# A change to a kernel

A Trainium2 kernel in raw Bass. Each change is traced through the code before it is run; then its result is given, and at the end why.

## The inputs

The reference program's inputs, by name, type and shape:

~~~text
x: float32 [4, 256, 128]
ctx_1024: float32 [4, 512, 128]
mask_Bx1xSxS2_ik1: int32 [4, 1, 256, 512]
L0_xattn_W_out: float32 [128, 128]
L0_xattn_b_out: float32 [128]
L0_ffn_gate_w: float32 [8, 128]
L0_ffn_gate_bias: float32 [8]
L0_ffn_w1: float32 [8, 256, 128]
L0_ffn_w2: float32 [8, 128, 256]
L0_ffn_w3: float32 [8, 256, 128]
L0_ffn_sw1: float32 [256, 128]
L0_ffn_sw2: float32 [128, 256]
L0_ffn_sw3: float32 [256, 128]
~~~

## The kernel

This version passes the check below. Parts that the changes do not touch are left out, as marked.

~~~python
from contextlib import ExitStack
import numpy as np
import concourse.bass as bass
from concourse import mybir
F32 = mybir.dt.float32
BF16 = mybir.dt.bfloat16
I32 = mybir.dt.int32
U32 = mybir.dt.uint32
F32R = mybir.dt.float32r
ALU = mybir.AluOpType
ACT = mybir.ActivationFunctionType
AX = mybir.AxisListType
P = 128
B, SQ, D, SK = 4, 256, 128, 512
HEADS, DH = 16, 8
GH = 4
GROUPS = HEADS // GH
STEPS = B * GROUPS
KT = SK // P
QT = SQ // P
TOK = B * SQ
TT = TOK // P
E, INTER, TOPK = 8, 256, 2
MT = INTER // P
HALF = 512
NHALF = TOK // HALF
HT = HALF // P
EPS = 1e-5
MASKED = -99957650920014020608.0
SCALE = 1.0 / float(np.sqrt(DH))
LOWEST = -3.0e38
MINUS_ONES = 0xBF80BF80
K_PARTS = [0, 0, 0, 1, 1, 2]
Q_PARTS = [0, 1, 2, 0, 1, 0]
SLOTS = len(K_PARTS)
SHIFT_ROW = 64
SUM_ROW = DH
C_ID, C_MEAN, C_ONE, C_LT = 0, P, 2 * P, 3 * P
C_W = 3 * P + E * E
EARLY = 4
UNITS = [(e, h) for h in range(NHALF) for e in range(EARLY)] + [(e, h) for e in range(EARLY, E + 1) for h in range(NHALF)]
LAG = 2
W_SLOTS = 5
def routed(v):
    return sum(e > 0 for e, _ in UNITS[:v])
def split_behind(v):
    e = W_SLOTS + (v - EARLY - 2) // 2
    return e if v > EARLY and (v - EARLY) % 2 == 0 and e <= E else None
def last_unit(e):
    return max(v for v, (f, _) in enumerate(UNITS) if f == e)
def build(nc, xT, ctxT, ctx, mask, wo, bo, gateT, gbias, ffn, cst, outT, comb):
    with ExitStack() as st:
        def sb(name, shape, dt=F32):
            return st.enter_context(nc.sbuf_tensor(name, shape, dt))
        def sem(name):
            return st.enter_context(nc.semaphore(name))
        def sems(name, n=2):
            return [sem(f"{name}{i}") for i in range(n)]
# ... lines 59 to 85 left out
        prob = [sb(f"prob{i}", [P, KT, GH, SQ]) for i in range(2)]
# ... lines 87 to 110 left out
        w_raw = [sb(f"w_raw{i}", [P, 3 * INTER]) for i in range(2)]
        w_p = [[sb(f"w_p{i}_{r}", [P, 3 * INTER], F32R)[:] for r in range(2)] for i in range(W_SLOTS - 2)]
        words = k_st[0][:].rearrange("p h k -> p (h k)").bitcast(F32R)
        w_p += [[words[:, 3 * INTER * (2 * i + r):3 * INTER * (2 * i + r + 1)] for r in range(2)] for i in range(2)]
        g_p = [[sb(f"g_p{i}_{r}", [P, MT, HALF], F32R) for r in range(2)] for i in range(2)]
        def reuse(i):
            return prob[0][:, i].rearrange("p j q -> p (j q)")
        sil = [reuse(0), reuse(1)]
        gat = [reuse(2), reuse(3)]
        cb = [prob[1][:, i, 0:HALF // SQ].rearrange("p j q -> p (j q)") for i in range(3)]
        ps = st.enter_context(nc.psum_tensor("ps", [P, 8, 512], F32))
        MAXB, PVB, MISC = 4, 6, 7
        H3 = [2, 4]
        def H1(v):
            return 0 if v else MAXB
        YB = 6
        cst_in, x0_in, x_in, k0_in, k_in, v_in, m0_in, m_in, wo_in, gate_in = [
            sem(n) for n in "cst_in x0_in x_in k0_in k_in v_in m0_in m_in wo_in gate_in".split()]
        k_stacked, q_stacked, shift_in = sems("k_stacked"), sems("q_stacked"), sems("shift_in")
# ... lines 130 to 138 left out
        rstd_ok, diag_ok, norm_ok = sems("rstd_ok"), sems("diag_ok"), sems("norm_ok")
        xh_ok, xl_ok = sem("xh_ok"), sem("xl_ok")
        lg_ok, r_chain, ex_in, ex_ok, cw_ok, cwT_ok = (
            sem("lg_ok"), sem("r_chain"), sem("ex_in"), sem("ex_ok"), sem("cw_ok"), sem("cwT_ok"))
        comb_out = sem("comb_out")
        cb_in = sems("cb_in", 3)
        w_in = sems("w_in")
        wh_ok, wl_ok = sem("wh_ok"), sem("wl_ok")
        h1_ok, h3_ok, sil_ok, scaled_ok = sem("h1_ok"), sem("h3_ok"), sem("sil_ok"), sem("scaled_ok")
        gat_ok, gh_ok, gl_ok, y_ok, ot_ok, out_done = (
            sem("gat_ok"), sem("gh_ok"), sem("gl_ok"), sem("y_ok"), sem("ot_ok"), sem("out_done"))
        def misc_ops(n, u, place):
            b, g = divmod(n, GROUPS)
            at = (g, u, place)
            ops = []
            if (u, place) == (1, "a") and n + 1 < STEPS:
                ops.append(("shift", n + 1))
            if b + 1 < B:
                ops += {(0, 0, "b"): [("mean1", b + 1)], (0, 2, "a"): [("var1", b + 1)],
                        (0, 3, "b"): [("bc1", b + 1)]}.get(at, [])
            if b:
                ops += {(1, 0, "a"): [("oT", b - 1)], (1, 0, "b"): [("wout", b - 1)], (1, 2, "a"): [("mean2", b - 1)],
                        (1, 3, "a"): [("var2", b - 1)], (2, 0, "b"): [("bc2", b - 1)],
                        (2, 2, "a"): [("gate", b - 1)]}.get(at, [])
            if (n, u, place) == CWT0:
                ops.append(("cwT", 0))
            return ops
        ROUTE0 = (GROUPS * 3 + 2, 0)
        CWT0 = (GROUPS * 3 + 3, 0, "b")
        VALUES_AT = {0: (0, 1), 1: (2, 3)}
        TURN_AT = 3
        SPLIT_AT = [(6, 2), (7, 0), (14, 0), (14, 2), (15, 0)]
        misc_all = [("mean1", 0), ("var1", 0), ("bc1", 0), ("shift", 0)]
        for n in range(STEPS):
            for u in range(KT):
                misc_all += misc_ops(n, u, "a") + misc_ops(n, u, "b")
        misc_all += [(w, B - 1) for w in ("oT", "wout", "mean2", "var2", "bc2", "gate")] + [("cwT", 1)]
        misc_at = {op: i for i, op in enumerate(misc_all)}
        block = st.enter_context(nc.Block())
        @block.sync
        def _(sp):
            sp.dma_start(xt[:, 0:SQ], xT[:, 0:SQ]).then_inc(x0_in, 16)
            sp.dma_start(cs[:], cst).then_inc(cst_in, 16)
            sp.dma_start(mask_i[:, 0:QT, :], mask[0:SQ].rearrange("(t p) k -> p t k", p=P)).then_inc(m0_in, 16)
            def stack(b):
                i = b % 2
                if b >= 2:
                    sp.wait_ge(scored, KT * GROUPS * (b - 1))
                else:
                    sp.wait_ge(stack_zero[i], 2)
                sp.wait_ge(kp_ok, b + 1)
                for s, part in enumerate(K_PARTS):
                    sp.dma_start(k_st[i][DH * s:DH * s + DH, :, :], k_part[:, part, :]).then_inc(k_stacked[i], 16)
                sp.wait_ge(qp_ok, b + 1)
                for s, part in enumerate(Q_PARTS):
                    sp.dma_start(q_st[i][DH * s:DH * s + DH, :, :], q_part[:, part, :]).then_inc(q_stacked[i], 16)
# ... lines 195 to 207 left out
            def load_w(e):
                sp.wait_ge(wl_ok, e - 1)
                sp.dma_start(w_raw[e % 2][:], ffn[e]).then_inc(w_in[e % 2], 16)
            def load_cb(v):
                e, h = UNITS[v]
                k = routed(v)
                if k >= 3:
                    sp.wait_ge(scaled_ok, k - 2)
                sp.dma_start(cb[k % 3], comb[e - 1:e, HALF * h:HALF * (h + 1)].broadcast_to([P, HALF])
                             ).then_inc(cb_in[k % 3], 16)
            def store_comb(h):
                sp.wait_ge(cwT_ok, h + 1)
                sp.dma_start(comb[:, HALF * h:HALF * (h + 1)].rearrange("e (t p) -> e t p", p=P), cwT[:]
                             ).then_inc(comb_out, 16)
                sp.wait_ge(comb_out, 16 * (h + 1))
# ... lines 223 to 239 left out
        def _(act):
            act.dma_start(kT[:, 0, :], ctxT[0]).then_inc(k0_in, 16)
            def square(i, b):
                act.wait_ge(dif_ok[i], b + 1)
                nc.scalar.activation(sq[i][:], dif[i][:], ACT.Square).then_inc(sq_ok[i], 1)
            square(0, 0)
            for first in (x0_in, cst_in, k0_in, m0_in):
                act.wait_ge(first, 16)
            act.dma_start(vN[:], ctx.rearrange("(t p) d -> p t d", p=P)).then_inc(v_in, 16)
            act.dma_start(kT[:, 1:, :], ctxT[1:].rearrange("b d k -> d b k")).then_inc(k_in, 16)
            act.dma_start(wo_sb[:], wo).then_inc(wo_in, 16)
            act.dma_start(bo_sb[:], bo).then_inc(wo_in, 16)
            act.dma_start(gate_sb[:], gateT).then_inc(gate_in, 16)
            act.dma_start(gb_sb[:], gbias.broadcast_to([P, E])).then_inc(gate_in, 16)
            def shift_row(n):
                b, g = divmod(n, GROUPS)
                act.wait_ge(misc_written, misc_at["shift", n] + 1)
                if n >= 2:
                    act.wait_ge(shift_in[n % 2], 16 * (n // 2))
                nc.scalar.copy(s_row[:, n % 2, :], ps[0:3 * GH, MISC, 0:SQ // 2].bitcast(BF16)).then_inc(srow_ok, 1)
                act.wait_ge(srow_ok, n + 1)
                if g == 0 and b >= 2:
                    act.wait_ge(scored, KT * GROUPS * (b - 1))
                if n == 0:
                    act.wait_ge(stack_zero[0], 2)
                if n == GROUPS:
                    act.wait_ge(stack_zero[1], 2)
                act.dma_start(q_st[b % 2][SHIFT_ROW:SHIFT_ROW + 3, GH * g:GH * g + GH, :], s_row[:, n % 2, :]
                              ).then_inc(shift_in[n % 2], 16)
            def pv_copy(n):
                act.wait_ge(pv_ok, n + 1)
                if n:
                    act.wait_ge(pvt_ok, n)
                nc.scalar.copy(pv_sb[:], ps[:, PVB, 0:SQ]).then_inc(pv_copied, 1)
            def oT_copy(b):
                act.wait_ge(misc_written, misc_at["oT", b] + 1)
                nc.scalar.copy(oT[:], ps[:, MISC, 0:SQ]).then_inc(oT_ok, 1)
            def cwT_copy(h):
                act.wait_ge(misc_written, misc_at["cwT", h] + 1)
                if h:
                    act.wait_ge(comb_out, 16 * h)
                nc.scalar.copy(cwT[:], ps[0:E * HT, MISC, 0:P]).then_inc(cwT_ok, 1)
            def route_exp(h):
                act.wait_ge(ex_in, h + 1)
                nc.scalar.activation(ex[:], ex[:], ACT.Exp).then_inc(ex_ok, 1)
            def x_high(b):
                act.wait_ge(norm_ok[1], b + 1)
                c = slice(SQ * b, SQ * (b + 1))
                nc.scalar.copy(xn2_p[0][:, c], xn2[:, c]).then_inc(xh_ok, 1)
            def w_high(e):
                act.wait_ge(w_in[e % 2], 16 * (e // 2 + 1))
                if e == 3:
                    act.wait_ge(scored, KT * GROUPS * (B - 1))
                if e >= W_SLOTS:
                    act.wait_ge(y_ok, last_unit(e - W_SLOTS) + 1)
                nc.scalar.copy(w_p[e % W_SLOTS][0], w_raw[e % 2][:]).then_inc(wh_ok, 1)
            def misc_use(what, i):
                if what == "shift":
                    shift_row(i)
                if what == "mean1":
                    square(0, i)
                if what == "mean2":
                    square(1, i)
                if what == "oT":
                    oT_copy(i)
                if what == "cwT":
                    cwT_copy(i)
            shift_row(0)
            for n in range(STEPS):
                for u in range(KT):
                    act.wait_ge(scored, KT * n + u + 1)
                    if n >= 2 and u == 0:
                        act.wait_ge(pv_ok, n - 1)
                    bank = 2 * (u % 2)
                    nc.scalar.activation(prob[n % 2][:, u].rearrange("p j q -> p (j q)"),
                                         ps[:, bank:bank + 2, :].rearrange("p a q -> p (a q)"),
                                         ACT.Exp, scale=SCALE).then_inc(exp_ok, 1)
# ... lines 317 to 326 left out
            def silu(v):
                act.wait_ge(h1_ok, v + 1)
                if v >= 2:
                    act.wait_ge(gat_ok, v - 1)
                nc.scalar.activation(sil[v % 2], ps[:, H1(v):H1(v) + MT, :].rearrange("p m t -> p (m t)"),
                                     ACT.Silu).then_inc(sil_ok, 1)
            def gate_high(v):
                act.wait_ge(gat_ok, v + 1)
                if v >= 2:
                    act.wait_ge(y_ok, v - 1)
                nc.scalar.copy(g_p[v % 2][0][:].rearrange("p m t -> p (m t)"), gat[v % 2]).then_inc(gh_ok, 1)
            pv_copy(STEPS - 1)
            silu(0)
            oT_copy(B - 1)
            silu(1)
            square(1, B - 1)
            gate_high(0)
            silu(2)
            x_high(B - 1)
            route_exp(1)
            gate_high(1)
            silu(3)
            gate_high(2)
            cwT_copy(1)
            silu(4)
            gate_high(3)
            for v in range(5, len(UNITS)):
                silu(v)
                gate_high(v - 1)
                if split_behind(v):
                    w_high(split_behind(v))
            gate_high(len(UNITS) - 1)
        @block.gpsimd
        def _(pool):
            G = nc.gpsimd
            G.memset(mhalf[:], -0.5).then_inc(v_zero, 1)
            G.memset(k_st[0][:].bitcast(U32), 0).then_inc(stack_zero[0], 1)
            pool.wait_ge(stack_zero[0], 2)
            G.memset(k_st[0][SHIFT_ROW:SHIFT_ROW + 3, :, :].bitcast(U32), MINUS_ONES).then_inc(ones_ok[0], 1)
            pool.wait_ge(ones_ok[0], 1)
            pool.wait_ge(v_zero, 1)
            def power(i, b):
                pool.wait_ge(var_ok[i], b + 1)
                G.tensor_tensor(rstd[i][:], vareps[i][:], mhalf[:], ALU.pow).then_inc(rstd_ok[i], 1)
            def split_q(b):
                pool.wait_ge(norm_ok[0], b + 1)
                pool.wait_ge(q_stacked[(b - 1) % 2], 16 * SLOTS * ((b - 1) // 2 + 1))
                G.tensor_copy(q_part[:, 0, :], qn[:]).then_inc(qp_chain, 1)
                pool.wait_ge(qp_chain, 3 * b + 1)
                G.tensor_tensor(q_rest[:], qn[:], q_part[:, 0, :], ALU.subtract).then_inc(qp_chain, 1)
                pool.wait_ge(qp_chain, 3 * b + 2)
                G.tensor_copy(q_part[:, 1, :], q_rest[:]).then_inc(qp_chain, 1)
                pool.wait_ge(qp_chain, 3 * b + 3)
                G.tensor_tensor(q_part[:, 2, :], q_rest[:], q_part[:, 1, :], ALU.subtract).then_inc(qp_ok, 1)
            def split_k(b):
                if b == 1:
                    pool.wait_ge(k_in, 16)
                pool.wait_ge(k_stacked[(b - 1) % 2], 16 * SLOTS * ((b - 1) // 2 + 1))
                G.tensor_copy(k_part[:, 0, :], kT[:, b, :]).then_inc(kp_chain, 1)
                pool.wait_ge(kp_chain, 3 * b + 1)
                G.tensor_tensor(k_rest[:], kT[:, b, :], k_part[:, 0, :], ALU.subtract).then_inc(kp_chain, 1)
                pool.wait_ge(kp_chain, 3 * b + 2)
                G.tensor_copy(k_part[:, 1, :], k_rest[:]).then_inc(kp_chain, 1)
                pool.wait_ge(kp_chain, 3 * b + 3)
                G.tensor_tensor(k_part[:, 2, :], k_rest[:], k_part[:, 1, :], ALU.subtract).then_inc(kp_ok, 1)
            def shift_parts(n):
                i = n % 2
                pool.wait_ge(max_taken, QT * GH * (n + 1))
                if n >= 2:
                    pool.wait_ge(srow_ok, n - 1)
                G.tensor_copy(s_part[:, i, :, 0, :], rmax[:, i]).then_inc(sp_chain, 1)
                pool.wait_ge(sp_chain, 3 * n + 1)
                G.tensor_tensor(s_rest[:], rmax[:, i], s_part[:, i, :, 0, :], ALU.subtract).then_inc(sp_chain, 1)
                pool.wait_ge(sp_chain, 3 * n + 2)
                G.tensor_copy(s_part[:, i, :, 1, :], s_rest[:]).then_inc(sp_chain, 1)
                pool.wait_ge(sp_chain, 3 * n + 3)
                G.tensor_tensor(s_part[:, i, :, 2, :], s_rest[:], s_part[:, i, :, 1, :],
                                ALU.subtract).then_inc(sp_ok, 1)
            def place_v(n):
                b, g = divmod(n, GROUPS)
                if n >= GROUPS:
                    pool.wait_ge(pv_ok, n - GROUPS + 1)
                G.tensor_copy(
                    v_st[:, g, :, :, 0:DH],
                    vN[:, KT * b:KT * b + KT, GH * DH * g:GH * DH * (g + 1)].rearrange("p t (j d) -> p t j d", d=DH)
                ).then_inc(v_placed, 1)
            def split_x(b):
                pool.wait_ge(norm_ok[1], b + 1)
                c = slice(SQ * b, SQ * (b + 1))
                G.tensor_copy(xn2_p[0][:, c], xn2[:, c]).then_inc(xh_ok, 1)
                pool.wait_ge(xh_ok, b + 1)
                G.tensor_tensor(xn2_p[1][:, c], xn2[:, c], xn2_p[0][:, c].bitcast(F32), ALU.subtract).then_inc(xl_ok, 1)
            def w_low(e):
                pool.wait_ge(wh_ok, e + 1)
                i = e % W_SLOTS
                G.tensor_tensor(w_p[i][1], w_raw[e % 2][:], w_p[i][0].bitcast(F32), ALU.subtract).then_inc(wl_ok, 1)
            power(0, 0)
            G.memset(v_st[:], 0.0).then_inc(v_zero, 1)
            pool.wait_ge(v_zero, 2)
            G.memset(v_st[:, :, :, :, SUM_ROW:SUM_ROW + 1], 1.0).then_inc(v_zero, 1)
            G.memset(k_st[1][:].bitcast(U32), 0).then_inc(stack_zero[1], 1)
            pool.wait_ge(stack_zero[1], 2)
            G.memset(k_st[1][SHIFT_ROW:SHIFT_ROW + 3, :, :].bitcast(U32), MINUS_ONES).then_inc(ones_ok[1], 1)
            pool.wait_ge(ones_ok[1], 1)
            pool.wait_ge(v_zero, 3)
            shift_parts(0)
            pool.wait_ge(v_in, 16)
            for n in range(GROUPS):
                place_v(n)
            split_k(1)
            shift_parts(1)
            for n in range(STEPS):
                b, g = divmod(n, GROUPS)
                for u in range(KT):
                    for what, i in misc_ops(n, u, "a"):
                        if what == "var1":
                            power(0, i)
                        if what == "var2":
                            power(1, i)
                    if u == 3 and n + 2 < STEPS:
                        shift_parts(n + 2)
                    for what, i in misc_ops(n, u, "b"):
                        if what == "bc1":
                            split_q(i)
                        if what == "bc2":
                            split_x(i)
                    if u == 2 and n and n + GROUPS - 1 < STEPS:
                        place_v(n + GROUPS - 1)
                    if g == 3 and u == 3 and b + 2 < B:
                        split_k(b + 2)
                    if (n, u) in SPLIT_AT:
                        w_low(SPLIT_AT.index((n, u)))
            def scale(v):
                k = routed(v)
                pool.wait_ge(cb_in[k % 3], 16 * (k // 3 + 1))
                pool.wait_ge(sil_ok, v + 1)
                s = sil[v % 2].rearrange("p (m t) -> p m t", m=MT)
                G.tensor_tensor(s, s, cb[k % 3].unsqueeze(1).broadcast_to([P, MT, HALF]), ALU.mult
                                ).then_inc(scaled_ok, 1)
            scale(1)
            power(1, B - 1)
            scale(2)
            scale(3)
            for v in range(EARLY + 1, len(UNITS)):
                scale(v)
                if split_behind(v):
                    w_low(split_behind(v))
        @block.vector
        def _(dve):
            V = nc.vector
            def norm_dif(i, b):
                src = (xt, x1)[i]
                dve.wait_ge(misc_written, misc_at[f"mean{i + 1}", b] + 1)
                if i == 1:
                    dve.wait_ge(x1_ok, b + 1)
                V.tensor_tensor(dif[i][:], src[:, SQ * b:SQ * (b + 1)], ps[:, MISC, 0:SQ],
                                ALU.subtract).then_inc(dif_ok[i], 1)
            def norm_var(i, b):
                dve.wait_ge(misc_written, misc_at[f"var{i + 1}", b] + 1)
                V.tensor_scalar(vareps[i][:], ps[:, MISC, 0:QT], EPS, None, ALU.add).then_inc(var_ok[i], 1)
            def norm_diag(i, b):
                dve.wait_ge(rstd_ok[i], b + 1)
                for t in range(QT):
                    ins = V.tensor_scalar(diag[i][:, t, :], ident, rstd[i][:, t:t + 1], None, ALU.mult)
                ins.then_inc(diag_ok[i], 1)
            def norm_out(i, b):
                dve.wait_ge(misc_written, misc_at[f"bc{i + 1}", b] + 1)
                if i == 0 and b:
                    dve.wait_ge(qp_ok, b)
                out = (qn[:], xn2[:, SQ * b:SQ * (b + 1)])[i]
                V.tensor_tensor(out, dif[i][:], ps[:, MISC, 0:SQ], ALU.mult).then_inc(norm_ok[i], 1)
            def masks(b):
                dve.wait_ge((m0_in, m_in)[b % 2], 16 * (b // 2 + 1))
                i = b % 2
                V.tensor_scalar(mask_b[:, QT * b:QT * (b + 1), :], mask_i[:, QT * i:QT * (i + 1), :], 0.0, MASKED,
                                ALU.is_equal, ALU.mult).then_inc(mask_ok, 1)
            def row_max(n, j, tiles=range(QT)):
                b = n // GROUPS
                if n >= 2 and j == 0 and tiles[0] == 0:
                    dve.wait_ge(sp_ok, n - 1)
                for t in tiles:
                    dve.wait_ge(max_scored, QT * (GH * n + j) + t + 1)
                    V.tensor_tensor_reduce(out=junk[:, t, :], in0=ps[:, MAXB + t, :], in1=mask_b[:, QT * b + t, :],
                                           scale=1.0, scalar=LOWEST, op0=ALU.add, op1=ALU.max,
                                           accum_out=rmax[:, n % 2, t, j:j + 1]).then_inc(max_taken, 1)
            def normalize(n):
                b, g = divmod(n, GROUPS)
                dve.wait_ge(pvt_ok, n + 1)
                o = ps[:, PVB, SQ:2 * SQ].rearrange("p (t j d) -> p t j d", t=QT, j=GH)
                V.reciprocal(rsum[:], o[:, :, :, SUM_ROW]).then_inc(rsum_ok, 1)
                dve.wait_ge(rsum_ok, n + 1)
                if g == 0 and b:
                    dve.wait_ge(misc_written, misc_at["oT", b - 1] + 1)
                V.tensor_tensor(o_nat[:, :, GH * g:GH * (g + 1), :], o[:, :, :, 0:DH],
                                rsum[:].unsqueeze(3).broadcast_to([P, QT, GH, DH]), ALU.mult).then_inc(on_ok, 1)
            def residual(b):
                dve.wait_ge(misc_written, misc_at["wout", b] + 1)
                if b == 0:
                    dve.wait_ge(wo_in, 32)
                V.scalar_tensor_tensor(out=x1[:, SQ * b:SQ * (b + 1)], in0=ps[:, MISC, 0:SQ], scalar=bo_sb[:, 0:1],
                                       in1=xt[:, SQ * b:SQ * (b + 1)], op0=ALU.add, op1=ALU.add).then_inc(x1_ok, 1)
            def gate_copy(b):
                dve.wait_ge(misc_written, misc_at["gate", b] + 1)
                V.tensor_copy(lg[:, QT * b:QT * (b + 1), :],
                              ps[:, MISC, 0:QT * E].rearrange("p (t e) -> p t e", e=E)).then_inc(lg_ok, 1)
            def misc_use(what, i):
                if what in ("mean1", "mean2"):
                    norm_dif(int(what[-1]) - 1, i)
                if what in ("var1", "var2"):
                    norm_var(int(what[-1]) - 1, i)
                if what in ("bc1", "bc2"):
                    norm_out(int(what[-1]) - 1, i)
                if what == "wout":
                    residual(i)
                if what == "gate":
                    gate_copy(i)
            def split(part, rest, src, chain, done):
                V.tensor_copy(part[:, 0, :], src).then_inc(chain, 1)
                dve.wait_ge(chain, 1)
                V.tensor_tensor(rest[:], src, part[:, 0, :], ALU.subtract).then_inc(chain, 1)
                dve.wait_ge(chain, 2)
                V.tensor_copy(part[:, 1, :], rest[:]).then_inc(chain, 1)
                dve.wait_ge(chain, 3)
                V.tensor_tensor(part[:, 2, :], rest[:], part[:, 1, :], ALU.subtract).then_inc(done, 1)
            steps = [0]
            def link(ins):
                steps[0] += 1
                ins.then_inc(r_chain, 1)
                dve.wait_ge(r_chain, steps[0])
            def route_scores(h):
                dve.wait_ge(lg_ok, 2 * (h + 1))
                l = lg[:, HT * h:HT * (h + 1), :]
                link(V.tensor_reduce(r1[:], l, AX.X, ALU.max))
                V.tensor_tensor(ex[:], l, r1[:].unsqueeze(2).broadcast_to([P, HT, E]), ALU.subtract).then_inc(ex_in, 1)
            def route_weights(h):
                dve.wait_ge(ex_ok, h + 1)
                if h == 0:
                    dve.wait_ge(gate_in, 32)
                link(V.tensor_reduce(r1[:], ex[:], AX.X, ALU.add))
                link(V.reciprocal(r1[:], r1[:]))
                link(V.tensor_tensor(scr[:], ex[:], r1[:].unsqueeze(2).broadcast_to([P, HT, E]), ALU.mult))
                link(V.tensor_tensor(bia[:], scr[:], gb_sb[:].unsqueeze(1).broadcast_to([P, HT, E]), ALU.add))
                other = bia[:].unsqueeze(2).broadcast_to([P, HT, E, E])
                own = bia[:].unsqueeze(3).broadcast_to([P, HT, E, E])
                V.tensor_tensor(gtm[:], other, own, ALU.is_gt).then_inc(r_chain, 1)
                steps[0] += 1
                link(V.tensor_tensor(eqm[:], other, own, ALU.is_equal))
                link(V.tensor_tensor(eqm[:], eqm[:], lower.rearrange("p (a b) -> p a b", a=E).unsqueeze(1)
                                     .broadcast_to([P, HT, E, E]), ALU.mult))
                link(V.tensor_tensor(gtm[:], gtm[:], eqm[:], ALU.add))
                link(V.tensor_reduce(rank[:], gtm[:], AX.X, ALU.add))
                if h:
                    dve.wait_ge(misc_written, misc_at["cwT", h - 1] + 1)
                V.scalar_tensor_tensor(out=cw[:].rearrange("p e t -> p t e"), in0=rank[:], scalar=float(TOPK),
                                       in1=scr[:], op0=ALU.is_lt, op1=ALU.mult).then_inc(cw_ok, 1)
            for i in range(2):
                V.memset(q_st[i][:].bitcast(U32), 0).then_inc(stack_zero[i], 1)
# ... lines 584 to 587 left out
            dve.wait_ge(kp_chain, 1)
            V.tensor_tensor(k_rest[:], kT[:, 0, :], k_part[:, 0, :], ALU.subtract).then_inc(kp_chain, 1)
            norm_var(0, 0)
            dve.wait_ge(kp_chain, 2)
            V.tensor_copy(k_part[:, 1, :], k_rest[:]).then_inc(kp_chain, 1)
            dve.wait_ge(kp_chain, 3)
            V.tensor_tensor(k_part[:, 2, :], k_rest[:], k_part[:, 1, :], ALU.subtract).then_inc(kp_ok, 1)
            norm_diag(0, 0)
            V.tensor_copy(identb[:, 0, :], ident).then_inc(identb_ok, 1)
            V.tensor_copy(identb[:, 1, :], ident).then_inc(identb_ok, 1)
            norm_out(0, 0)
            dve.wait_ge(norm_ok[0], 1)
            split(q_part, q_rest, qn[:], qp_chain, qp_ok)
            masks(0)
            dve.wait_ge(mask_ok, 1)
            for n in range(2):
                for j in range(GH):
                    row_max(n, j)
            for n in range(STEPS):
                b, g = divmod(n, GROUPS)
                for u in range(KT):
                    if n + 2 < STEPS:
                        if u == 0 and (n + 2) % GROUPS == 0:
                            dve.wait_ge(mask_ok, (n + 2) // GROUPS + 1)
                        row_max(n + 2, u, [0])
                    for op in misc_ops(n, u, "a"):
                        misc_use(*op)
                    if n + 2 < STEPS:
                        row_max(n + 2, u, [1])
                    if u == TURN_AT and n:
                        normalize(n - 1)
                    for op in misc_ops(n, u, "b"):
                        misc_use(*op)
                        if op[0] == "mean1":
                            masks(b + 1)
                    if (g, u) == (0, 2) and b + 1 < B:
                        norm_diag(0, b + 1)
                    if (g, u) == (1, 3) and b:
                        norm_diag(1, b - 1)
                    if (n, u) == ROUTE0:
                        route_scores(0)
                    if (n, u) == (ROUTE0[0], ROUTE0[1] + 1):
                        route_weights(0)
            normalize(STEPS - 1)
            def gate_unit(v):
                dve.wait_ge(h3_ok, v + 1)
                if UNITS[v][0]:
                    dve.wait_ge(scaled_ok, routed(v + 1))
                else:
                    dve.wait_ge(sil_ok, v + 1)
                if v >= 2:
                    dve.wait_ge(gl_ok, v - 1)
                bank = H3[v % 2]
                V.tensor_tensor(gat[v % 2], sil[v % 2], ps[:, bank:bank + MT, :].rearrange("p m t -> p (m t)"),
                                ALU.mult).then_inc(gat_ok, 1)
            def gate_low(v):
                dve.wait_ge(gh_ok, v + 1)
                V.tensor_tensor(g_p[v % 2][1][:].rearrange("p m t -> p (m t)"), gat[v % 2],
                                g_p[v % 2][0][:].bitcast(F32).rearrange("p m t -> p (m t)"),
                                ALU.subtract).then_inc(gl_ok, 1)
            residual(B - 1)
            norm_dif(1, B - 1)
            gate_unit(0)
            norm_var(1, B - 1)
            norm_diag(1, B - 1)
            norm_out(1, B - 1)
            gate_low(0)
            c = slice(SQ * (B - 1), SQ * B)
            dve.wait_ge(xh_ok, B)
            V.tensor_tensor(xn2_p[1][:, c], xn2[:, c], xn2_p[0][:, c].bitcast(F32), ALU.subtract).then_inc(xl_ok, 1)
            gate_copy(B - 1)
            route_scores(1)
            gate_unit(1)
            gate_low(1)
            route_weights(1)
            gate_unit(2)
            gate_low(2)
            gate_unit(3)
            gate_low(3)
            for v in range(4, len(UNITS)):
                gate_unit(v)
                gate_low(v)
            for h in range(NHALF):
                dve.wait_ge(y_ok, len(UNITS) - NHALF + h + 1)
                V.tensor_tensor(x1[:, h * HALF:(h + 1) * HALF], ps[:, YB + h, :], x1[:, h * HALF:(h + 1) * HALF],
                                ALU.add).then_inc(ot_ok, 1)
        @block.tensor
        def _(pe):
            T = nc.tensor
            READ = {"mean1": dif_ok[0], "mean2": dif_ok[1], "var1": var_ok[0], "var2": var_ok[1], "bc1": norm_ok[0],
                    "bc2": norm_ok[1], "shift": srow_ok, "wout": x1_ok, "gate": lg_ok, "oT": oT_ok, "cwT": cwT_ok}
            def misc_free(k):
                if k:
                    what, i = misc_all[k - 1]
                    pe.wait_ge(READ[what], i + 1)
            def misc_op(what, i):
                misc_free(misc_at[what, i])
                out = ps[:, MISC, :]
                if what in ("mean1", "mean2"):
                    src = xt if what == "mean1" else x1
                    if what == "mean1":
                        pe.wait_ge(*((x_in, 16) if i else (x0_in, 16)))
                    else:
                        pe.wait_ge(x1_ok, i + 1)
                    ins = T.matmul(out[:, 0:SQ], mean_w, src[:, SQ * i:SQ * (i + 1)], start=True, stop=True)
                if what in ("var1", "var2"):
                    z = int(what[-1]) - 1
                    pe.wait_ge(sq_ok[z], i + 1)
                    for t in range(QT):
                        ins = T.matmul(out[:, t:t + 1], sq[z][:, P * t:P * (t + 1)], mean_w[:, 0:1], start=True, stop=True)
                if what in ("bc1", "bc2"):
                    z = int(what[-1]) - 1
                    pe.wait_ge(diag_ok[z], i + 1)
                    ins = T.matmul(out[:, 0:SQ], ones, diag[z][:].rearrange("p t q -> p (t q)"), start=True, stop=True)
                if what == "shift":
                    pe.wait_ge(sp_ok, i + 1)
                    for t in range(QT):
                        ins = T.transpose(out[0:3 * GH, P // 2 * t:P // 2 * (t + 1)].bitcast(BF16),
                                          s_part[:, i % 2, t].rearrange("p r j -> p (r j)"), identb[:, 0, :])
                if what == "oT":
                    pe.wait_ge(on_ok, GROUPS * (i + 1))
                    for t in range(QT):
                        ins = T.transpose(out[:, P * t:P * (t + 1)], o_nat[:, t].rearrange("p h d -> p (h d)"), ident)
                if what == "wout":
                    if i == 0:
                        pe.wait_ge(wo_in, 32)
                    pe.wait_ge(oT_ok, i + 1)
                    ins = T.matmul(out[:, 0:SQ], wo_sb[:], oT[:], start=True, stop=True)
                if what == "gate":
                    if i == 0:
                        pe.wait_ge(gate_in, 32)
                    pe.wait_ge(norm_ok[1], i + 1)
                    for t in range(QT):
                        ins = T.matmul(out[:, E * t:E * (t + 1)], xn2[:, SQ * i + P * t:SQ * i + P * (t + 1)], gate_sb[:],
                                       start=True, stop=True)
                if what == "cwT":
                    pe.wait_ge(cw_ok, i + 1)
                    ins = T.transpose(out[0:E * HT, 0:P], cw[:].rearrange("p e t -> p (e t)"), ident)
                ins.then_inc(misc_written, 1)
            def max_scores(n, j, tiles=range(QT)):
                b, g = divmod(n, GROUPS)
                if g == 0 and j == 0 and tiles[0] == 0:
                    pe.wait_ge(ones_ok[b % 2], 1)
                    pe.wait_ge(k_stacked[b % 2], 16 * SLOTS * (b // 2 + 1))
                    pe.wait_ge(q_stacked[b % 2], 16 * SLOTS * (b // 2 + 1))
                h = GH * g + j
                for t in tiles:
                    r = QT * (GH * n + j) + t
                    if r >= QT:
                        pe.wait_ge(max_taken, r - QT + 1)
                    T.matmul(ps[:, MAXB + t, :], q_st[b % 2][:, h, P * t:P * (t + 1)], k_st[b % 2][:, h, :],
                             start=True, stop=True).then_inc(max_scored, 1)
            def scores(n, u):
# ... lines 741 to 743 left out
                if KT * n + u >= 2:
                    pe.wait_ge(exp_ok, KT * n + u - 1)
                for a in range(2):
                    out = ps[:, 2 * (u % 2) + a, :]
# ... lines 748 to 751 left out
                    for t in range(QT):
                        ins = T.matmul(out.rearrange("p (c q) -> p c q", c=2)[:, :, P * t:P * (t + 1)],
                                       mask_b[:, QT * b + t, P * u:P * (u + 1)], identb[:],
                                       start=False, stop=(t == QT - 1), skip_group_check=True)
                ins.then_inc(scored, 1)
            def values(n, tiles):
                pe.wait_ge(exp_ok, KT * n + tiles[-1] + 1)
                if tiles[0] == 0:
                    pe.wait_ge(v_placed, n + 1)
# ... lines 761 to 767 left out
                if tiles[-1] == KT - 1:
                    ins.then_inc(pv_ok, 1)
            def transpose_out(n):
                pe.wait_ge(pv_copied, n + 1)
                for t in range(QT):
                    ins = T.transpose(ps[:, PVB, SQ + P * t:SQ + P * (t + 1)], pv_sb[:, P * t:P * (t + 1)], ident)
                ins.then_inc(pvt_ok, 1)
            def three(bank, lhs, rhs, start=True, stop=True):
                for k, (a, b) in enumerate([(0, 0), (0, 1), (1, 0)]):
                    ins = T.matmul(ps[:, bank, :], lhs[a], rhs[b], start=start and k == 0, stop=stop and k == 2,
                                   skip_group_check=True)
                return ins
            def w_part(v, first):
                w = w_p[UNITS[v][0] % W_SLOTS]
                return [w[r][:, first:first + P] for r in range(2)]
            def h1(v, tiles=range(MT)):
                e, h = UNITS[v]
                pe.wait_ge(wl_ok, e + 1)
                pe.wait_ge(xl_ok, 2 * (h + 1))
                if v == 1:
                    pe.wait_ge(exp_ok, KT * STEPS - 1)
                if v > 1:
                    pe.wait_ge(sil_ok, v)
                x = [xn2_p[r][:, HALF * h:HALF * (h + 1)] for r in range(2)]
                for m in tiles:
                    ins = three(H1(v) + m, w_part(v, P * m), x)
                if tiles[-1] == MT - 1:
                    ins.then_inc(h1_ok, 1)
            pe.wait_ge(cst_in, 16)
            misc_op("mean1", 0)
            misc_op("var1", 0)
            misc_op("bc1", 0)
            pe.wait_ge(identb_ok, 2)
            for j in range(GH):
                max_scores(0, j)
            for j in range(GH):
                if j == 2:
                    misc_op("shift", 0)
                max_scores(1, j)
            pe.wait_ge(mask_ok, 1)
            for n in range(STEPS):
                for u in range(KT):
                    if (n, u) == (STEPS - 1, 0):
                        pe.wait_ge(max_taken, QT * GH * STEPS)
                        h1(0)
                    if n + 2 < STEPS:
                        max_scores(n + 2, u, [0])
                    scores(n, u)
# ... lines 816 to 823 left out
                    for op in misc_ops(n, u, "b"):
                        misc_op(*op)
            def h3(v, tiles=range(MT)):
                h = UNITS[v][1]
                if v >= 2:
                    pe.wait_ge(gat_ok, v - 1)
                elif v == 1:
                    pe.wait_ge(sil_ok, 1)
                else:
                    pe.wait_ge(exp_ok, KT * STEPS)
                x = [xn2_p[r][:, HALF * h:HALF * (h + 1)] for r in range(2)]
                for m in tiles:
                    ins = three(H3[v % 2] + m, w_part(v, INTER + P * m), x)
                if tiles[-1] == MT - 1:
                    ins.then_inc(h3_ok, 1)
            def down(v):
                e, h = UNITS[v]
                pe.wait_ge(gl_ok, v + 1)
                for m in range(MT):
                    ins = three(YB + h, w_part(v, 2 * INTER + P * m), [g_p[v % 2][r][:, m, :] for r in range(2)],
                                start=(e == 0 and m == 0), stop=(e == E and m == MT - 1))
                ins.then_inc(y_ok, 1)
            last = B - 1
            values(STEPS - 1, range(KT - 1))
            values(STEPS - 1, [KT - 1])
            h1(1, [0])
            transpose_out(STEPS - 1)
            h1(1, [1])
            misc_op("oT", last)
# ... lines 853 to 859 left out
            misc_op("bc2", last)
            h3(2)
            misc_op("gate", last)
            pe.wait_ge(on_ok, STEPS)
            down(0)
            h1(3)
            down(1)
            h3(3)
            h1(4)
            down(2)
            misc_op("cwT", 1)
            misc_free(len(misc_all))
            h3(4)
            down(3)
            for v in range(5, len(UNITS) + LAG):
                if v < len(UNITS):
                    h1(v)
                    h3(v)
                if v > 5:
                    down(v - LAG)
def kernel(**inputs):
    import concourse.bacc as _bacc
    from concourse.bass_utils import run_bass_kernel_spmd as _run
    a = {k: np.asarray(v) for k, v in inputs.items()}
    order = np.arange(D).reshape(HEADS, DH).T.reshape(-1)
    def up(w, sw):
        return np.concatenate([sw[None], w]).transpose(0, 2, 1)[:, order]
    def down(w, sw):
        w = np.concatenate([sw[None], w])[:, order].transpose(0, 2, 1)
        return w.reshape(E + 1, MT, P, D).transpose(0, 2, 1, 3).reshape(E + 1, P, MT * D)
    ffn = np.concatenate([up(a["L0_ffn_w1"], a["L0_ffn_sw1"]), up(a["L0_ffn_w3"], a["L0_ffn_sw3"]),
                          down(a["L0_ffn_w2"], a["L0_ffn_sw2"])], axis=2)
    cst = np.zeros((P, C_W), np.float32)
    cst[:, C_ID:C_ID + P] = np.eye(P)
    cst[:, C_MEAN:C_MEAN + P] = 1.0 / D
    cst[:, C_ONE:C_ONE + P] = 1.0
    cst[:, C_LT:] = np.tril(np.ones((E, E)), -1).reshape(-1)
    arrays = {
        "xT": a["x"].reshape(TOK, D).T[order], "ctxT": a["ctx_1024"].transpose(0, 2, 1)[:, order],
        "ctx": a["ctx_1024"].reshape(B * SK, D), "mask": a["mask_Bx1xSxS2_ik1"].reshape(TOK, SK),
        "wo": a["L0_xattn_W_out"].T[:, order], "bo": a["L0_xattn_b_out"][order].reshape(D, 1),
        "gateT": a["L0_ffn_gate_w"].T[order], "gbias": a["L0_ffn_gate_bias"].reshape(1, E), "ffn": ffn, "cst": cst,
    }
    arrays = {f"in_{k}": np.ascontiguousarray(v) for k, v in arrays.items()}
    nc = _bacc.Bacc("TRN2", target_bir_lowering=False, num_devices=1)
    args = [nc.dram_tensor(k, v.shape, mybir.dt.from_np(v.dtype), kind="ExternalInput").ap() for k, v in arrays.items()]
    out = nc.dram_tensor("out_0_dram", (P, TOK), F32, kind="ExternalOutput").ap()
    comb = nc.dram_tensor("comb_dram", (E, TOK), F32, kind="Internal").ap()
    build(nc, *args, out, comb)
    r = _run(nc, [arrays], core_ids=[0])
    got = np.asarray(r.results[0]["out_0_dram"])
    y = np.empty((TOK, D), np.float32)
    y[:, order] = got.T
    return y.reshape(B, SQ, D)
~~~

## The check

Each version is built for the chip and then run in the instruction-level simulator with its race detector on. The run must end, and the outputs must be finite and agree with the reference within bounds. A version can fail by a data race, a semaphore race, a deadlock, NaN or inf, wrong values, a read of memory that it has not written, or a refusal by the build. The simulator fills memory that was never written with NaN and refuses most reads of bytes that still belong to an earlier tile.

## Change 1, to the kernel above

~~~diff
--- before.py
+++ after.py
@@ -39,6 +39,7 @@
 C_W = 3 * P + E * E
 EARLY = 4
 UNITS = [(e, h) for h in range(NHALF) for e in range(EARLY)] + [(e, h) for e in range(EARLY, E + 1) for h in range(NHALF)]
+LAST = len(UNITS) - 1
 LAG = 2
 W_SLOTS = 5
 def routed(v):
@@ -117,6 +118,7 @@
             return prob[0][:, i].rearrange("p j q -> p (j q)")
         sil = [reuse(0), reuse(1)]
         gat = [reuse(2), reuse(3)]
+        weighted_h3 = prob[1][:, KT - 1].rearrange("p j q -> p (j q)")
         cb = [prob[1][:, i, 0:HALF // SQ].rearrange("p j q -> p (j q)") for i in range(3)]
         ps = st.enter_context(nc.psum_tensor("ps", [P, 8, 512], F32))
         MAXB, PVB, MISC = 4, 6, 7
@@ -145,17 +147,20 @@
         w_in = sems("w_in")
         wh_ok, wl_ok = sem("wh_ok"), sem("wl_ok")
         h1_ok, h3_ok, sil_ok, scaled_ok = sem("h1_ok"), sem("h3_ok"), sem("sil_ok"), sem("scaled_ok")
-        gat_ok, gh_ok, gl_ok, y_ok, ot_ok, out_done = (
-            sem("gat_ok"), sem("gh_ok"), sem("gl_ok"), sem("y_ok"), sem("ot_ok"), sem("out_done"))
+        gat_ok, gh_ok, gl0_ok, gl_ok, y_ok, ot_ok, out_done = (
+            sem("gat_ok"), sem("gh_ok"), sem("gl0_ok"), sem("gl_ok"), sem("y_ok"), sem("ot_ok"), sem("out_done"))
+        weighted = sem("weighted")
+        def low_ready(v):
+            return (gl_ok, v) if v else (gl0_ok, 1)
         def misc_ops(n, u, place):
             b, g = divmod(n, GROUPS)
             at = (g, u, place)
             ops = []
             if (u, place) == (1, "a") and n + 1 < STEPS:
                 ops.append(("shift", n + 1))
-            if b + 1 < B:
-                ops += {(0, 0, "b"): [("mean1", b + 1)], (0, 2, "a"): [("var1", b + 1)],
-                        (0, 3, "b"): [("bc1", b + 1)]}.get(at, [])
+            if b + 2 < B:
+                ops += {(3, 0, "b"): [("mean1", b + 2)], (3, 2, "a"): [("var1", b + 2)],
+                        (3, 3, "b"): [("bc1", b + 2)]}.get(at, [])
             if b:
                 ops += {(1, 0, "a"): [("oT", b - 1)], (1, 0, "b"): [("wout", b - 1)], (1, 2, "a"): [("mean2", b - 1)],
                         (1, 3, "a"): [("var2", b - 1)], (2, 0, "b"): [("bc2", b - 1)],
@@ -168,7 +173,7 @@
         VALUES_AT = {0: (0, 1), 1: (2, 3)}
         TURN_AT = 3
         SPLIT_AT = [(6, 2), (7, 0), (14, 0), (14, 2), (15, 0)]
-        misc_all = [("mean1", 0), ("var1", 0), ("bc1", 0), ("shift", 0)]
+        misc_all = [("mean1", 0), ("var1", 0), ("bc1", 0), ("mean1", 1), ("shift", 0), ("var1", 1), ("bc1", 1)]
         for n in range(STEPS):
             for u in range(KT):
                 misc_all += misc_ops(n, u, "a") + misc_ops(n, u, "b")
@@ -304,6 +309,7 @@
                     oT_copy(i)
                 if what == "cwT":
                     cwT_copy(i)
+            square(0, 1)
             shift_row(0)
             for n in range(STEPS):
                 for u in range(KT):
@@ -341,21 +347,30 @@
             silu(1)
             square(1, B - 1)
             gate_high(0)
+            gate_high(1)
             silu(2)
             x_high(B - 1)
             route_exp(1)
-            gate_high(1)
             silu(3)
             gate_high(2)
             cwT_copy(1)
             silu(4)
             gate_high(3)
-            for v in range(5, len(UNITS)):
+            for v in range(5, LAST):
                 silu(v)
                 gate_high(v - 1)
                 if split_behind(v):
                     w_high(split_behind(v))
-            gate_high(len(UNITS) - 1)
+            act.wait_ge(gat_ok, LAST - 1)
+            for m in range(MT):
+                act.wait_ge(h1_ok, LAST + m + 1)
+                nc.scalar.activation(sil[LAST % 2][:, HALF * m:HALF * (m + 1)], ps[:, m, :], ACT.Silu).then_inc(sil_ok, 1)
+                if m == 0:
+                    gate_high(LAST - 1)
+            act.wait_ge(y_ok, LAST - 1)
+            for m in range(MT):
+                act.wait_ge(gat_ok, LAST + m + 1)
+                nc.scalar.copy(g_p[LAST % 2][0][:, m, :], gat[LAST % 2][:, HALF * m:HALF * (m + 1)]).then_inc(gh_ok, 1)
         @block.gpsimd
         def _(pool):
             G = nc.gpsimd
@@ -430,11 +445,14 @@
             pool.wait_ge(ones_ok[1], 1)
             pool.wait_ge(v_zero, 3)
             shift_parts(0)
-            pool.wait_ge(v_in, 16)
-            for n in range(GROUPS):
-                place_v(n)
+            power(0, 1)
             split_k(1)
             shift_parts(1)
+            pool.wait_ge(v_in, 16)
+            place_v(0)
+            split_q(1)
+            for n in range(1, GROUPS):
+                place_v(n)
             for n in range(STEPS):
                 b, g = divmod(n, GROUPS)
                 for u in range(KT):
@@ -452,7 +470,7 @@
                             split_x(i)
                     if u == 2 and n and n + GROUPS - 1 < STEPS:
                         place_v(n + GROUPS - 1)
-                    if g == 3 and u == 3 and b + 2 < B:
+                    if (g, u) == (2, 1) and b + 2 < B:
                         split_k(b + 2)
                     if (n, u) in SPLIT_AT:
                         w_low(SPLIT_AT.index((n, u)))
@@ -465,9 +483,12 @@
                                 ).then_inc(scaled_ok, 1)
             scale(1)
             power(1, B - 1)
+            pool.wait_ge(gh_ok, 1)
+            G.tensor_tensor(g_p[0][1][:].rearrange("p m t -> p (m t)"), gat[0],
+                            g_p[0][0][:].bitcast(F32).rearrange("p m t -> p (m t)"), ALU.subtract).then_inc(gl0_ok, 1)
             scale(2)
             scale(3)
-            for v in range(EARLY + 1, len(UNITS)):
+            for v in range(EARLY + 1, LAST):
                 scale(v)
                 if split_behind(v):
                     w_low(split_behind(v))
@@ -600,9 +621,16 @@
             split(q_part, q_rest, qn[:], qp_chain, qp_ok)
             masks(0)
             dve.wait_ge(mask_ok, 1)
-            for n in range(2):
-                for j in range(GH):
-                    row_max(n, j)
+            for j in range(GH):
+                row_max(0, j)
+            misc_use("mean1", 1)
+            row_max(1, 0)
+            row_max(1, 1)
+            misc_use("var1", 1)
+            row_max(1, 2)
+            norm_diag(0, 1)
+            row_max(1, 3)
+            misc_use("bc1", 1)
             for n in range(STEPS):
                 b, g = divmod(n, GROUPS)
                 for u in range(KT):
@@ -618,10 +646,10 @@
                         normalize(n - 1)
                     for op in misc_ops(n, u, "b"):
                         misc_use(*op)
-                        if op[0] == "mean1":
-                            masks(b + 1)
-                    if (g, u) == (0, 2) and b + 1 < B:
-                        norm_diag(0, b + 1)
+                    if (g, u) == (0, 0) and b + 1 < B:
+                        masks(b + 1)
+                    if (g, u) == (3, 2) and b + 2 < B:
+                        norm_diag(0, b + 2)
                     if (g, u) == (1, 3) and b:
                         norm_diag(1, b - 1)
                     if (n, u) == ROUTE0:
@@ -636,7 +664,7 @@
                 else:
                     dve.wait_ge(sil_ok, v + 1)
                 if v >= 2:
-                    dve.wait_ge(gl_ok, v - 1)
+                    dve.wait_ge(*low_ready(v - 2))
                 bank = H3[v % 2]
                 V.tensor_tensor(gat[v % 2], sil[v % 2], ps[:, bank:bank + MT, :].rearrange("p m t -> p (m t)"),
                                 ALU.mult).then_inc(gat_ok, 1)
@@ -649,24 +677,40 @@
             norm_dif(1, B - 1)
             gate_unit(0)
             norm_var(1, B - 1)
+            gate_unit(1)
             norm_diag(1, B - 1)
             norm_out(1, B - 1)
-            gate_low(0)
+            gate_low(1)
             c = slice(SQ * (B - 1), SQ * B)
             dve.wait_ge(xh_ok, B)
             V.tensor_tensor(xn2_p[1][:, c], xn2[:, c], xn2_p[0][:, c].bitcast(F32), ALU.subtract).then_inc(xl_ok, 1)
             gate_copy(B - 1)
             route_scores(1)
-            gate_unit(1)
-            gate_low(1)
+            gate_unit(2)
             route_weights(1)
-            gate_unit(2)
             gate_low(2)
             gate_unit(3)
             gate_low(3)
-            for v in range(4, len(UNITS)):
+            for v in range(4, LAST - 1):
                 gate_unit(v)
                 gate_low(v)
+            gate_unit(LAST - 1)
+            k = routed(LAST)
+            tiles = [slice(HALF * m, HALF * (m + 1)) for m in range(MT)]
+            dve.wait_ge(cb_in[k % 3], 16 * (k // 3 + 1))
+            dve.wait_ge(h3_ok, LAST + 1)
+            V.tensor_tensor(weighted_h3.rearrange("p (m t) -> p m t", m=MT), ps[:, H3[LAST % 2]:H3[LAST % 2] + MT, :],
+                            cb[k % 3].unsqueeze(1).broadcast_to([P, MT, HALF]), ALU.mult).then_inc(weighted, 1)
+            gate_low(LAST - 1)
+            dve.wait_ge(weighted, 1)
+            for m in range(MT):
+                dve.wait_ge(sil_ok, LAST + m + 1)
+                V.tensor_tensor(gat[LAST % 2][:, tiles[m]], sil[LAST % 2][:, tiles[m]], weighted_h3[:, tiles[m]],
+                                ALU.mult).then_inc(gat_ok, 1)
+            for m in range(MT):
+                dve.wait_ge(gh_ok, LAST + m + 1)
+                V.tensor_tensor(g_p[LAST % 2][1][:, m, :], gat[LAST % 2][:, tiles[m]],
+                                g_p[LAST % 2][0][:, m, :].bitcast(F32), ALU.subtract).then_inc(gl_ok, 1)
             for h in range(NHALF):
                 dve.wait_ge(y_ok, len(UNITS) - NHALF + h + 1)
                 V.tensor_tensor(x1[:, h * HALF:(h + 1) * HALF], ps[:, YB + h, :], x1[:, h * HALF:(h + 1) * HALF],
@@ -791,8 +835,8 @@
                 x = [xn2_p[r][:, HALF * h:HALF * (h + 1)] for r in range(2)]
                 for m in tiles:
                     ins = three(H1(v) + m, w_part(v, P * m), x)
-                if tiles[-1] == MT - 1:
-                    ins.then_inc(h1_ok, 1)
+                    if m == MT - 1 or v == LAST:
+                        ins.then_inc(h1_ok, 1)
             pe.wait_ge(cst_in, 16)
             misc_op("mean1", 0)
             misc_op("var1", 0)
@@ -800,10 +844,14 @@
             pe.wait_ge(identb_ok, 2)
             for j in range(GH):
                 max_scores(0, j)
-            for j in range(GH):
-                if j == 2:
-                    misc_op("shift", 0)
-                max_scores(1, j)
+            misc_op("mean1", 1)
+            max_scores(1, 0)
+            max_scores(1, 1)
+            misc_op("shift", 0)
+            max_scores(1, 2)
+            misc_op("var1", 1)
+            max_scores(1, 3)
+            misc_op("bc1", 1)
             pe.wait_ge(mask_ok, 1)
             for n in range(STEPS):
                 for u in range(KT):
@@ -838,8 +886,11 @@
                     ins.then_inc(h3_ok, 1)
             def down(v):
                 e, h = UNITS[v]
-                pe.wait_ge(gl_ok, v + 1)
                 for m in range(MT):
+                    if v < LAST:
+                        pe.wait_ge(*low_ready(v))
+                    else:
+                        pe.wait_ge(gl_ok, v + m)
                     ins = three(YB + h, w_part(v, 2 * INTER + P * m), [g_p[v % 2][r][:, m, :] for r in range(2)],
                                 start=(e == 0 and m == 0), stop=(e == E and m == MT - 1))
                 ins.then_inc(y_ok, 1)
@@ -866,15 +917,18 @@
             down(1)
             h3(3)
             h1(4)
+            h3(4)
             down(2)
             misc_op("cwT", 1)
             misc_free(len(misc_all))
-            h3(4)
             down(3)
             for v in range(5, len(UNITS) + LAG):
-                if v < len(UNITS):
+                if v < LAST:
                     h1(v)
                     h3(v)
+                if v == LAST:
+                    h3(v)
+                    h1(v)
                 if v > 5:
                     down(v - LAG)
 def kernel(**inputs):
~~~

### Trace

1. Hunks in order.
- `LAST` = 17 (8 + 10 units).
- `weighted_h3` aliases `prob[1][:, 3]`.
- New semaphores `gl0_ok`, `weighted`; new `low_ready`.
- `mean1/var1/bc1` of b+2 move to g=3; those of batch 1 move to the prologue (`misc_all`, bank 7).
- ACT: `square(0, 1)` early, `gate_high(1)` before `silu(2)`, unit 17 by halves.
- Pool: prologue reordered, `split_k(b + 2)` at (2,1), low part of unit 0, `scale(17)` dropped.
- DVE: prologue interleaved, `masks` and `norm_diag` regated, `gate_unit(1)`/`gate_unit(2)` earlier, unit 17 by halves.
- PE: `h1_ok` twice for unit 17, prologue order, `down` waits, `h3(4)` earlier, `h3(17)` before `h1(17)`.

2. Does the PE order match `misc_all`? PE issues mean1 0, var1 0, bc1 0, mean1 1, shift 0, var1 1, bc1 1: identical, indices 0 to 6. In the loop both sides use `misc_ops`; at g=3 the only neighbours are shift at u=1 "a" and cwT at n=15, where b+2<B is false. `misc_free` therefore names the real predecessor.

3. Can the prologue block in a circle? PE mean1 1 needs `x_in` 16 (its DMA is in the left-out sync lines) and `norm_ok[0]` 1. DVE takes `row_max(0, *)`, then `norm_dif(0, 1)` at `misc_written` 4, giving `dif_ok[0]` 2. ACT squares, then waits for `misc_written` 5. PE shift 0 needs `dif_ok[0]` 2 and `sp_ok` 1; Pool reaches `shift_parts(0)` at `max_taken` 8. `max_scores(1, 2)` needs `max_taken` 11 and 12, and `row_max(1, 1)` makes 12. PE var1 1 needs `srow_ok` 1 and `sq_ok[0]` 2, both available. After `row_max(1, 2)` gives 14, `max_scores(1, 3)` runs. `norm_diag(0, 1)` needs `rstd_ok[0]` 2 from `power(0, 1)`, which stands directly behind `shift_parts(0)`. PE bc1 1 follows, then `norm_out(0, 1)` with `qp_ok` 1. No wait points backwards.

4. Buffers in the prologue: is `dif[0]`, `sq[0]` or `diag[0]` overwritten too soon? `norm_dif(0, 1)` waits for `misc_written` 4, past var1 0 (which followed `square(0, 0)`) and bc1 0. `square(0, 1)` follows `dif_ok` 2, hence var1 0's read. `norm_diag(0, 1)` follows `norm_out(0, 0)`, which waited for bc1 0. `split_q(1)` waits for `norm_ok[0]` 2, behind DVE's `qp_ok` 1, and for `q_stacked[0]` 96, so `q_part` and `q_rest` are free; `qp_chain` then goes 4, 5, 6.

5. Pool prologue: `shift_parts(1)` needs `max_taken` 16, which precedes `norm_out(0, 1)` on DVE. `place_v(0)` is behind that, and no PE instruction before the main loop needs `v_placed`. `split_q(1)` needs nothing that waits for `place_v(1)`.

6. Middle trip, b=0: mean1 2 at n=3, u=0; var1 at u=2; `norm_diag(0, 2)` at u=2 on DVE; bc1 at u=3 "b", with `qp_ok` >= 2 from `split_q(1)`. Pool's `split_q(2)` waits for `norm_ok[0]` 3 and `q_stacked[1]` 96. `split_k(2)` at n=2, u=1 waits for `k_stacked[1]` 96, from stack(1), whose inputs are the prologue splits. For b=1, `split_k(3)` at n=6 waits for `k_stacked[0]` 192: stack(2) needs `scored` 16 (end of n=3) and `kp_ok` 3 (n=2). Batch 2 is first used by `max_scores(8, 0)` at n=6. The sync order in lines 195-207 is left out; nothing printed makes a cycle. `masks(b + 1)` keeps its place at (0,0).

7. Unit 0's low part: with `gl_ok` no longer counting unit 0, are the waits shifted? DVE calls `gate_low(1)` first, so `gl_ok` = v after unit v; `low_ready(v)` asks v. `gate_unit(2)` asks `gl0_ok` 1. Pool reads `gat[0]` after `gh_ok` 1, and the next writer of `g_p[0][1]`, `gate_low(2)`, waits `gh_ok` 3, where ACT waited `y_ok` 1 from `down(0)`, itself behind `gl0_ok`. Pool touches SBUF only, as the Trainium skill on PSUM requires.

8. Early tail: ACT's `gate_high(1)` needs `gat_ok` 2 before `x_high(3)`. DVE's `gate_unit(1)` needs `h3_ok` 2 and `scaled_ok` 1. The PE lines 853-859 are left out, but `h3(2)` is printed after bc2, and `h3_ok` counts in order, so `h3(1)` should lie before it. `scale(1)` is first on Pool, before `power(1, 3)`, whose `var_ok` precedes `gate_unit(1)`. DVE then does `norm_diag`, so bc2 can run. `gate_unit(2)` needs `scaled_ok` 2, from `silu(2)`, which precedes `x_high` on ACT. `h3(4)` needs `gat_ok` 3, available before `down(2)`; banks 2 and 3 have by then been read.

9. Unit 17 counts. `h1_ok`: 17 from units 0-16, then 18 and 19; ACT asks 18, 19. `sil_ok`: 17, then 18, 19; DVE asks 18, 19. `gat_ok`: 17, then 18, 19; ACT asks the same. `gh_ok`: `gate_high(16)` makes 17, then 18, 19; DVE asks 18, 19. `gl_ok`: 16 after unit 16, then 17, 18; `down(17)` asks 17+m. All agree. `scaled_ok`: scales 1-3 and 5-16 make 15 = `routed(17)`, what `gate_unit(16)` asks.

10. Unit 17 order. PE `h3(17)` needs `gat_ok` 16, `h1(17)` needs `sil_ok` 17; then ACT's first half, then `gate_high(16)` with `gat_ok` 17 and `y_ok` 15 (`down(14)`, already issued). DVE's `weighted_h3` needs only `h3_ok` 18 and `cb_in[0]` 16*(5+1)=96, so `gate_low(16)` follows. ACT's `y_ok` 16 needs `down(15)`, whose `gl_ok` 15 is old. No circle. The load itself waits `scaled_ok` 13, freeing `cb[0]` of k=12.

11. Memory there: `weighted_h3` overwrites a `prob[1]` tile whose last reader, `values(15, [3])`, precedes `h3(17)` on PE; `cb` uses tiles 0-2. `weighted` fences the read. Is `gat[1]` overwritten while `gate_low(15)` reads it, the `low_ready(15)` wait being absent? Both are on DVE; the skill on VectorE says a following op starts only when the pipe empties, its warning concerning read-after-write. Besides, `gate_unit(16)`, issued later, signalled `gat_ok` 17 and came back through `gh_ok` 17. ACT's own reader is behind `gh_ok` 16. `g_p[1]` is rewritten only behind `y_ok` 16.

12. Banks: ACT reads bank 0 while PE fills bank 1; DVE reads 4-5; `down` fills 6-7. The final adds ask `y_ok` 17 and 18, one bank each. The product has only one PSUM input, which is legal, and its shapes are [P,2,512] throughout.

13. Weighing: the counts, orders and aliases close. The riskiest new access is the DVE read of `cb[0]` and write of `weighted_h3`, closed by `cb_in` 96 and `h3_ok` 18. Residual doubt lies in the left-out sync and PE lines. A pass is forecast.

Verdict before the run: it passes the check (chance of passing: 87 in 100).

### Result

The version passed the check.

## Why change 1 passed

A near version failed with a semaphore race:

~~~text
SemaphoreRace: PE (I-3059) waits for semaphore $177 gl_ok >= 1, which can be met by Pool (I-905) (incremented it to 1) and also by DVE (I-1456) (incremented it to 2): on hardware the wait may pass after either.
~~~

From that version to this one (the hunks that bear on the fault; 6 others are left out):

~~~diff
--- before.py
+++ after.py
@@ -146,6 +148,9 @@
         wh_ok, wl_ok = sem("wh_ok"), sem("wl_ok")
         h1_ok, h3_ok, sil_ok, scaled_ok = sem("h1_ok"), sem("h3_ok"), sem("sil_ok"), sem("scaled_ok")
-        gat_ok, gh_ok, gl_ok, y_ok, ot_ok, out_done = (
-            sem("gat_ok"), sem("gh_ok"), sem("gl_ok"), sem("y_ok"), sem("ot_ok"), sem("out_done"))
+        gat_ok, gh_ok, gl0_ok, gl_ok, y_ok, ot_ok, out_done = (
+            sem("gat_ok"), sem("gh_ok"), sem("gl0_ok"), sem("gl_ok"), sem("y_ok"), sem("ot_ok"), sem("out_done"))
+        weighted = sem("weighted")
+        def low_ready(v):
+            return (gl_ok, v) if v else (gl0_ok, 1)
         def misc_ops(n, u, place):
             b, g = divmod(n, GROUPS)
@@ -472,8 +486,8 @@
             pool.wait_ge(gh_ok, 1)
             G.tensor_tensor(g_p[0][1][:].rearrange("p m t -> p (m t)"), gat[0],
-                            g_p[0][0][:].bitcast(F32).rearrange("p m t -> p (m t)"), ALU.subtract).then_inc(gl_ok, 1)
+                            g_p[0][0][:].bitcast(F32).rearrange("p m t -> p (m t)"), ALU.subtract).then_inc(gl0_ok, 1)
             scale(2)
             scale(3)
-            for v in range(EARLY + 1, len(UNITS)):
+            for v in range(EARLY + 1, LAST):
                 scale(v)
                 if split_behind(v):
@@ -651,5 +665,5 @@
                     dve.wait_ge(sil_ok, v + 1)
                 if v >= 2:
-                    dve.wait_ge(gl_ok, v - 1)
+                    dve.wait_ge(*low_ready(v - 2))
                 bank = H3[v % 2]
                 V.tensor_tensor(gat[v % 2], sil[v % 2], ps[:, bank:bank + MT, :].rearrange("p m t -> p (m t)"),
@@ -856,6 +887,9 @@
             def down(v):
                 e, h = UNITS[v]
-                pe.wait_ge(gl_ok, v + 1)
                 for m in range(MT):
+                    if v < LAST:
+                        pe.wait_ge(*low_ready(v))
+                    else:
+                        pe.wait_ge(gl_ok, v + m)
                     ins = three(YB + h, w_part(v, 2 * INTER + P * m), [g_p[v % 2][r][:, m, :] for r in range(2)],
                                 start=(e == 0 and m == 0), stop=(e == E and m == MT - 1))
~~~

The easiest place to break is the low half of unit 0, which Pool now computes while DVE starts with `gate_low(1)`. The two subtractions wait on different counts of `gh_ok` (1 for Pool, 2 for DVE), and nothing orders one behind the other.

In the near version both raised `gl_ok`. The message says so: PE's `gl_ok >= 1` "can be met by Pool (I-905)" and also by DVE (I-1456). That wait is likely the one in `down(0)`, from `pe.wait_ge(gl_ok, v + 1)` at v = 0. If DVE finished first, `down(0)` could read `g_p[0][1]` before Pool had written it (not run).

Here Pool's subtraction ends in `.then_inc(gl0_ok, 1)`, and `return (gl_ok, v) if v else (gl0_ok, 1)` sends both users of unit 0, `down(0)` and `gate_unit(2)`, to that semaphore. `gl_ok` then has DVE as its only incrementer, on one in-order queue. It stands at v after unit v and reaches 16 after unit 16, then 17 and 18 for the halves of unit 17, which `pe.wait_ge(gl_ok, v + m)` asks for.

The deciding rule comes from the message: a wait must not be satisfiable by either of two unordered increments. In the original kernel `gate_low(0)` also ran on DVE, so `gl_ok` had one source.

On a chip. No chip run of this version is shown, and a pass in the simulator leaves that open.

The trace in hindsight. Step 7 decided it: the split into `gl0_ok` and `gl_ok` and the value v were traced correctly. On the semaphores it tested only shifted counts, though (its other checks were of the buffers); it did not ask whether two engines raise one semaphore, and step 13 ranked the `cb[0]` read and the `weighted_h3` write above it.

Step 11 is false in "a following op starts only when the pipe empties": the skill page on VectorE adds that a next op that is not held starts earlier. The step's other reason, `gh_ok` 17 behind `gate_unit(16)`, carries the point.

The unit 17 counts recompute correctly: 18 and 19 for `h1_ok`, `sil_ok`, `gat_ok` and `gh_ok`, 15 for `scaled_ok`, 96 for `cb_in[0]`.

Steps 3, 6 and 8 rested partly on left-out lines; for the checker the pass settles those doubts.

To carry over. When one unit of a counted series moves to another engine, list every engine that increments the semaphore: if, for some wait, an increment that the wait does not count is ordered neither after the wait nor after the increments that it counts, give the moved increment its own semaphore or add such an order, and recount every waiter's threshold.
